# A change to a kernel

A Trainium2 kernel in raw Bass. Each change is traced through the code before it is run; then its result is given, and at the end why.

## The inputs

From the reference program:

~~~python
kernel_name = 'mk_hybrid_d2_jaxref_r8_e9aa1a'
~~~

The reference program's inputs, by name, type and shape:

~~~text
L0_attn_a_x: float32 [8, 512, 128]
L0_attn_a_Wq: float32 [128, 128]
L0_attn_a_bq: float32 [128]
L0_attn_a_Wk: float32 [128, 128]
L0_attn_a_bk: float32 [128]
L0_attn_a_Wv: float32 [128, 128]
L0_attn_a_bv: float32 [128]
L0_attn_a_Wo: float32 [128, 128]
L0_attn_a_bo: float32 [128]
L0_attn_b_W_qkv: float32 [128, 384]
L0_attn_b_u_qkv: float32 [384]
L0_attn_b_sigma_qkv: float32 [1]
L0_attn_b_W_proj: float32 [128, 128]
L0_attn_b_u_proj: float32 [128]
L0_attn_b_sigma_proj: float32 [1]
L0_ffn_Wr: float32 [128, 8]
L0_ffn_W1: float32 [8, 128, 512]
L0_ffn_W2: float32 [8, 512, 128]
L1_attn_a_norm1_w: float32 [128]
L1_attn_a_norm2_w: float32 [128]
L1_attn_a_g_wq: float32 [128, 128]
L1_attn_a_g_kv_down: float32 [128, 32]
L1_attn_a_g_k_up: float32 [32, 32]
L1_attn_a_g_v_up: float32 [32, 32]
L1_attn_a_g_wo: float32 [128, 128]
L1_attn_a_l_wq: float32 [128, 128]
L1_attn_a_l_wk: float32 [128, 32]
L1_attn_a_l_wv: float32 [128, 32]
L1_attn_a_l_wo: float32 [128, 128]
L1_attn_b_Wu: float32 [256, 128]
L1_attn_b_bu: float32 [256]
L1_attn_b_Wv: float32 [256, 128]
L1_attn_b_bv: float32 [256]
L1_attn_b_Wo: float32 [128, 256]
L1_attn_b_bo: float32 [128]
L1_attn_b_zero: float32 [8, 1]
L1_attn_b_pos: float32 [8, 255]
L1_ffn_qweights: int32 [6, 128, 128]
L1_ffn_scales: float32 [6, 128, 8]
L1_ffn_biases: float32 [6, 128]
L1_ffn_lora_a: float32 [6, 32, 128]
L1_ffn_lora_b: float32 [6, 128, 32]
L1_ffn_ln_gamma: float32 [3, 128]
L1_ffn_ln_beta: float32 [3, 128]
~~~

## The kernel

This version passes the check below. Parts that the changes do not touch are left out, as marked.

~~~python
from contextlib import ExitStack
import numpy as np
import concourse.bass as bass
from concourse import mybir
F32 = mybir.dt.float32
BF16 = mybir.dt.bfloat16
FP16 = mybir.dt.float16
I32 = mybir.dt.int32
U32 = mybir.dt.uint32
ALU = mybir.AluOpType
ACT = mybir.ActivationFunctionType
AX = mybir.AxisListType
# ... lines 13 to 16 left out
H, HD = 16, 8
# ... lines 18 to 28 left out
    def at(self, n, c=None):
        c = self.per if c is None else c
        return n * self.per + (self.lead * self.per + c)
class Waited:
    sems = {}
def hold(eng, sem, value):
    eng.wait_ge(sem, value)
    if not isinstance(value, int):
        eng.sem_inc(Waited.sems[str(eng.engine)], 1)
class Pair:
    def __init__(self, sems, per, lead):
        self.sems, self.per, self.lead = sems, per, lead
    def at(self, n, p, c=None):
        c = self.per if c is None else c
        return n * (self.per // 2) + (self.lead * self.per + c - p * (self.per // 2))
class Stage:
    def __init__(self, nc, name):
        self.nc, self.name, self.ctx, self.credits, self.sems = nc, name, ExitStack(), [], []
# ... lines 47 to 51 left out
    def sb(self, name, shape, dt):
        return self.ctx.enter_context(self.nc.sbuf_tensor(f"{self.name}_{name}", shape, dt))
    def counter(self, name, per=1, lead=0):
        self.sems.append(self.ctx.enter_context(self.nc.semaphore(f"{self.name}_{name}")))
        s = Signal(self.sems[-1], per, lead)
# ... lines 57 to 59 left out
    def pair(self, name, per, lead=0):
        s = Pair([self.ctx.enter_context(self.nc.semaphore(f"{self.name}_{name}{p}")) for p in range(2)], per, lead)
        self.sems += s.sems
        for sem in s.sems if lead else []:
            self.credits.append(Signal(sem, per, lead))
        return s
    def clear(self):
        for sem in self.sems:
# ... lines 68 to 87 left out
class Steps:
# ... lines 89 to 95 left out
    def end(self):
        assert self.c == self.counted.per, (self.counted.per, self.c)
class Norm:
# ... lines 99 to 116 left out
    def stats(self, dve, n, p):
# ... lines 118 to 125 left out
        steps.end()
# ... lines 127 to 129 left out
    def powers(self, pool, n, p):
# ... lines 131 to 151 left out
        steps.end()
# ... lines 153 to 199 left out
def linear_attention(nc, k):
    with Stage(nc, "lin") as st:
# ... lines 202 to 205 left out
        QUOT = P + H
# ... lines 207 to 216 left out
        den = st.sb("den", [P, 2, 2, H], F32)
        rden = st.sb("rden", [P, 2, 2, H], F32)
# ... lines 219 to 242 left out
        def walk_woven(eng, body):
            body(0, 0, None, None)
            with eng.Fori(0, B // 2 - 1) as i:
                body(i * 2 + 1, 1, i * 2, 0)
                body(i * 2 + 2, 0, i * 2 + 1, 1)
            body(B - 1, 1, B - 2, 0)
            body(None, None, B - 1, 1)
        @block.scalar
        def _(act):
# ... lines 252 to 260 left out
            def copy_quotients(n, p):
                act.wait_ge(q_turned.sem, q_turned.at(n))
                act.wait_ge(out_ready.sem, out_ready.at(n - 2))
                act.activation(aT[:, p, :], ps_sum, ACT.Copy).then_inc(aT_ready.sem, 1)
            walk(act, front, copy_quotients)
        @block.tensor
        def _(pe):
# ... lines 268 to 300 left out
            def body(n, p, n_back, p_back):
# ... lines 302 to 311 left out
            walk_woven(pe, body)
        @block.vector
        def _(dve):
# ... lines 315 to 320 left out
            def phi_k(n, p, steps):
# ... lines 322 to 328 left out
                steps.end()
# ... lines 330 to 333 left out
            def divide(n, p):
# ... lines 335 to 341 left out
                for b in range(2):
                    ins = dve.tensor_tensor(quot[:, 2 * b:2 * b + 2, :].rearrange("p j (h d) -> p j h d", d=HD),
                                            numden[:, b, :, 0:P].rearrange("p j (h d) -> p j h d", d=HD),
                                            rden[:, b, :, :].unsqueeze(3).to_broadcast([P, 2, H, HD]), ALU.mult)
# ... lines 346 to 350 left out
            def body(n, p, first=False):
                feed.vector(dve, n, p)
                steps = Steps(dve, phi, n)
                if not first:
# ... lines 355 to 364 left out
            body(1, 1, True)
            with dve.Fori(1, B // 2) as i:
                body(i * 2, 0)
                body(i * 2 + 1, 1)
# ... lines 369 to 376 left out
RING = 8
# ... lines 378 to 388 left out
def experts(nc, k, io, name):
    earlier, k.expert_layers = k.expert_layers, k.expert_layers + 1
    with Stage(nc, name) as st:
# ... lines 392 to 434 left out
        loaded = st.counter("loaded")
# ... lines 436 to 450 left out
        left = st.counter("products_left", 1, RING)
# ... lines 452 to 477 left out
        def _(sp):
            st.credit(sp)
            sp.dma_start(W1[:, :, :], io["W1"].rearrange("e h f -> h e f")).then_inc(loaded.sem, 16)
            for e in range(E):
                sp.dma_start(W2[:, e, :].rearrange("f (c h) -> f c h", c=C),
                             io["W2"][e].rearrange("(c f) h -> f c h", c=C)).then_inc(loaded.sem, 16)
# ... lines 484 to 494 left out
            def fetch(g, u):
                at = sp.value_load(tile_of[0:1, bass.ds(step(g, u), 1)], min_val=0, max_val=SORTED_ROWS // P - 1)
                sp.wait_ge(left.sem, left.at(step(g, u - RING)))
# ... lines 498 to 500 left out
            hold(sp, left.sem, left.at(STEPS - 1))
# ... lines 502 to 506 left out
        def _(pool):
# ... lines 508 to 513 left out
            def scatter(n, p, last=None):
# ... lines 515 to 520 left out
                for j in range(T):
                    if last is not None and j == T - 3:
                        gone(*last)
                    for s in range(2):
                        pool.indirect_dma_start(k.sorted_rows, bass.IndirectOffsetOnAxis(target[:, p, s, j:j + 1], 0),
                                                row[:, p, j, s, :], None).then_inc(scattered.sems[p], 16)
            def gone(n, p):
                hold(pool, scattered.sems[p], scattered.at(n, p))
# ... lines 529 to 545 left out
            def confirm(g, u):
                full, _ = sent.of(u)
                hold(pool, full.sem, full.at(g))
                pool.sem_inc(left.sem, 1)
# ... lines 550 to 569 left out
        def _(pe):
# ... lines 571 to 586 left out
            pe.wait_ge(loaded.sem, 16 * (E + 1))
# ... lines 588 to 612 left out
        def _(dve):
            def front(n, p):
                feed.vector(dve, n, p)
            def route(n, p):
# ... lines 617 to 653 left out
                steps.end()
# ... lines 655 to 684 left out
            steps.end()
            dve.wait_ge(loaded.sem, 16 * (E + 1))
# ... lines 687 to 704 left out
def grouped_project(nc, k, name, scratch, stacks, W, rope, norm_of, h):
    HEADS = H + KVH
    with Stage(nc, name) as st:
# ... lines 708 to 737 left out
        at = 2 * rope * 4 * T
# ... lines 739 to 744 left out
        def _(sp):
            st.credit(sp)
            def back(n, p):
                for which, (parts, to) in enumerate(((qparts, scratch.q), (kparts, scratch.k))):
# ... lines 749 to 751 left out
                    for i in range(2):
                        part = dst[HD * i:HD * i + HD].rearrange("d h t -> h d t")
                        sp.dma_start(part, parts[:, p, i, :]).then_inc(sent.sems[p], 16)
                hold(sp, copied.sem, copied.at(n))
                sp.dma_start(scratch.v[bass.ds(n, 1)].rearrange("a p t f -> (a p) t f"), v[:, p, :, :]).then_inc(sent.sems[p], 16)
            walk(sp, lambda n, p: None, back)
            for n in (B - 2, B - 1):
                hold(sp, sent.sems[n % 2], sent.at(n, n % 2))
        @block.gpsimd
        def _(pool):
            norm.setup(pool)
            def back(n, p):
# ... lines 764 to 773 left out
                steps.end()
# ... lines 775 to 781 left out
        def _(act):
            def turned_x(n, p):
                feed.scalar(act, n, p, qkv_ready, qkv_ready.at(n - 2))
            def copies(n, p):
# ... lines 786 to 788 left out
                act.wait_ge(sent.sems[p], sent.at(n - 2, p))
# ... lines 790 to 839 left out
        def _(dve):
# ... lines 841 to 846 left out
            def back(n, p, first=False):
# ... lines 848 to 855 left out
                steps.end()
                if not first:
# ... lines 858 to 870 left out
                steps.end()
# ... lines 872 to 914 left out
class Scratch:
    def __init__(self, nc, name, dt, parts, kv_heads):
        self.dt, self.parts, self.kv_heads = dt, parts, kv_heads
        self.q = nc.dram_tensor(f"{name}_scratch_q", [B, parts * HD, H, S], dt, kind="Internal").ap()
        self.k = nc.dram_tensor(f"{name}_scratch_k", [B, parts * HD, kv_heads, S], dt, kind="Internal").ap()
        self.v = nc.dram_tensor(f"{name}_scratch_v", [B, P, T, kv_heads * HD], F32, kind="Internal").ap()
        self.m = nc.dram_tensor(f"{name}_scratch_m", [B, 3 * H, S], BF16, kind="Internal").ap()
# ... lines 922 to 925 left out
class Stacks:
    def __init__(self, st, parts, kv_heads, dt):
        self.used = parts * (parts + 1) // 2 * HD if parts == 3 else parts * parts * HD
        self.dt, self.kv_heads, self.guard = dt, kv_heads, parts == 3
        self.q = st.sb("qst", [P, 2, H, S], dt)
        self.k = st.sb("kst", [P, 2, kv_heads, S], dt)
        self.vpad = st.sb("vpad", [P, 2, T, H, 32], F32)
    def fill(self, eng, k, filled):
        free = P - self.used
        kw = self.kv_heads * S
        for p in range(2):
            zeros = k.zero_row.bitcast(self.dt)
            eng.dma_start(self.q[self.used:P, p, :, :].rearrange("p h t -> p (h t)"), zeros.to_broadcast([free, H * S])).then_inc(filled.sem, 16)
            rows = [(self.used, P, zeros)]
            if self.guard:
# ... lines 941 to 943 left out
            eng.dma_start(self.vpad[:, p, :, :, :].rearrange("p t h c -> p (t h c)"),
                          k.pad_row.to_broadcast([P, T * H * 32])).then_inc(filled.sem, 16)
        return 16 * 2 * (2 + len(rows))
def soft_project(nc, k, scratch, stacks):
    with Stage(nc, "sproj") as st:
# ... lines 949 to 966 left out
        def _(sp):
            st.credit(sp)
            def front(n, p):
                for which, to in ((0, scratch.q), (1, scratch.k)):
                    hold(sp, high.sem, high.at(n, which + 1))
                    hold(sp, low.sem, low.at(n, which + 1))
                    dst = batch_of(to, n)
                    for i in range(3):
                        part = dst[HD * i:HD * i + HD]
                        sp.dma_start(part.rearrange("d h t -> h d t"), parts[:, p, which, i, :]).then_inc(sent.sems[p], 16)
                hold(sp, v_copied.sem, v_copied.at(n))
                sp.dma_start(scratch.v[bass.ds(n, 1)].rearrange("a p t f -> (a p) t f"), v[:, p, :, :]).then_inc(sent.sems[p], 16)
            walk(sp, front, lambda n, p: None)
            for n in (B - 2, B - 1):
                hold(sp, sent.sems[n % 2], sent.at(n, n % 2))
        @block.gpsimd
        def _(pool):
            norm.setup(pool)
            def front(n, p):
                norm.powers(pool, n + 1, 1 - p)
                hold(pool, sent.sems[p], sent.at(n - 2, p))
                for which in range(2):
                    hold(pool, middle.sem, middle.at(n, which + 1))
                    pool.tensor_tensor(parts[:, p, which, 2, :], rest[:, which, :], parts[:, p, which, 1, :], ALU.subtract).then_inc(low.sem, 1)
            norm.powers(pool, 0, 0)
            walk(pool, front, lambda n, p: None)
        @block.scalar
        def _(act):
            fills = stacks.fill(act, k, filled)
            def back(n, p):
                act.wait_ge(sent.sems[p], sent.at(n - 2, p))
                for which in range(2):
                    act.wait_ge(qk_ready.sem, qk_ready.at(n, which + 1))
                    act.activation(parts[:, p, which, 0, :], ps_qk[which], ACT.Copy).then_inc(high.sem, 1)
                act.wait_ge(v_ready.sem, v_ready.at(n))
                act.activation(v[:, p, :, :], ps_v.rearrange("p (a b) -> p a b", a=T), ACT.Copy).then_inc(v_copied.sem, 1)
                for which in range(2):
                    act.wait_ge(rest_ready.sem, rest_ready.at(n, which + 1))
                    act.activation(parts[:, p, which, 1, :], rest[:, which, :], ACT.Copy).then_inc(middle.sem, 1)
            walk(act, lambda n, p: feed.scalar(act, n, p, v_ready, v_ready.at(n - 2)), back)
            act.wait_ge(filled.sem, fills)
        @block.tensor
        def _(pe):
            def front(n, p):
                feed.tensor(pe, n, p)
                pe.wait_ge(feed.xT_ready.sem, feed.xT_ready.at(n))
                for which in range(2):
                    pe.wait_ge(rest_ready.sem, rest_ready.at(n - 1, which + 1))
                    pe.matmul(ps_qk[which], k.Wqkv_s[:, which * P:(which + 1) * P], feed.xT[:, p, :],
                              start=True, stop=True).then_inc(qk_ready.sem, 1)
                pe.wait_ge(v_copied.sem, v_copied.at(n - 1))
                for j in range(T):
                    ins = pe.matmul(ps_v[:, j * P:(j + 1) * P], feed.xT[:, p, j * P:(j + 1) * P], k.Wqkv_s[:, 2 * P:3 * P],
                                    start=True, stop=True)
                ins.then_inc(v_ready.sem, 1)
            walk(pe, front, lambda n, p: None)
        @block.vector
        def _(dve):
            def back(n, p):
                dve.wait_ge(low.sem, low.at(n - 1))
                for which in range(2):
                    dve.wait_ge(high.sem, high.at(n, which + 1))
                    dve.tensor_tensor(rest[:, which, :], ps_qk[which], parts[:, p, which, 0, :], ALU.subtract).then_inc(rest_ready.sem, 1)
            norm.stats(dve, 0, 0)
            walk(dve, lambda n, p: feed.vector(dve, n, p), back)
CAUSAL = [(0, 0, 512), (1, 512, 384), (3, 896, 128), (2, 1024, 256)]
LOCAL = [(0, 0, P + WIN), (1, P + WIN, P + WIN), (2, 2 * (P + WIN), P + WIN), (3, 512, P)]
CAUSAL_Q = [[(3, 0, 512)], [(2, 512, 384), (0, 896, 128)], [(1, 1024, 256)]]
LOCAL_END = 3 * (P + WIN)
def attend(nc, k, name, scratch, stacks, Wo, guard, local, add_to):
    dt = scratch.dt
    segs = sorted(LOCAL if local else CAUSAL)
    width = S + P if local else 1280
    kvh = scratch.kv_heads
    mask = k.keep_band if local else k.keep_causal
    scale = float(np.float32(HD) ** np.float32(-0.5))
    if scratch.parts == 3:
        q_rows = [(0, 0, 3), (3, 0, 2), (5, 0, 1)]
        k_rows = [(0, 0), (1, 0), (2, 0), (3, 1), (4, 1), (5, 2)]
    else:
        q_rows = [(0, 0, 2), (2, 0, 2)]
        k_rows = [(0, 0), (1, 0), (2, 1), (3, 1)]
    loads = len(q_rows) + len(k_rows) + guard
    HALF = H // 2
    LATER = 4 if guard else 5
    with Stage(nc, name) as st:
        ring = [k.ps[:, 3 * r:3 * r + 3, :].rearrange("p b f -> p (b f)") for r in range(2)]
        exp_ring = [ring[0], ring[0]] if guard else ring
        sums = [k.ps[:, 6, :], k.ps[:, 7, :]]
        turned_max = k.ps[:, 3, :].bitcast(BF16)
        qst, kst, vpad = stacks.q, stacks.k, stacks.vpad
        v = st.sb("v", [P, 2, T, kvh * HD], F32)
        pt = st.sb("pt", [P, 2, 4, width], F32)
        summed = st.sb("summed", [P, 2, S], F32)
        rden = st.sb("rden", [P, 2, T, 8], F32)
        quotient = st.sb("quotient", [P, T, P], F32)
        aT = st.sb("aT", [P, S], F32)
        if guard:
            mx = st.sb("mx", [P, T, H], F32)
            mrest = st.sb("mrest", [P, T, H], F32)
            mparts = st.sb("mparts", [P, T, 3, H], BF16)
            mT = st.sb("mT", [3 * H, S], BF16)
        loaded = [st.pair("loaded", (loads + 1) * 16)] + ([st.pair("second_half_loaded", loads * 16)] if guard else [])
        v_padded = st.counter("v_padded", 4, 2)
        s_ready = st.counter("s_ready", 3 * H)
        max_done = st.counter("max_done", 3 * H, 1)
        m_split = st.counter("m_split", 4)
        m_turned = st.counter("m_turned")
        m_copied = st.counter("m_copied", 1, 1)
        m_stored = st.counter("m_stored", 16, 1)
        m_rows = st.counter("m_rows", 16)
        e_ready = st.counter("e_ready", H, 2)
        exp_done = st.counter("exp_done", H, 1)
        kept = exp_done if guard else st.counter("kept", 2 * H)
        pv_done = st.counter("pv_done", 4, 2)
        drained = st.counter("sums_copied", 2)
        sums_turned = st.counter("sums_turned")
        divided = st.counter("division_steps", 2, 1)
        q_turned = st.counter("quotients_turned")
        a_ready = st.counter("a_ready", 1, 1)
        out_ready = st.counter("out_ready", 1, 1)
        added = st.counter("added", 1, 1)
        block = st.block()
        def batches(eng, body, end=None):
            body(0, 0, True, False)
            with eng.Fori(0, B // 2 - 1) as i:
                body(i * 2 + 1, 1, False, False)
                body(i * 2 + 2, 0, False, False)
            body(B - 1, 1, False, True)
            if end:
                end(B - 1)
        def first_heads(i):
            return range(min(i * H // 13, H), min((i + 1) * H // 13, H))
        @block.sync
        def _(sp):
            st.credit(sp)
            def load(n, p, half=None):
                heads = slice(0, H) if half is None else slice(HALF * half, HALF * (half + 1))
                hold(sp, e_ready.sem, e_ready.at(n - 2, heads.stop))
                sem = loaded[half or 0].sems[p]
                q, kk = batch_of(scratch.q, n), batch_of(scratch.k, n)
                for row, first, count in q_rows:
                    sp.dma_start(qst[HD * row:HD * (row + count), p, heads, :], q[HD * first:HD * (first + count), heads, :]).then_inc(sem, 16)
                for row, part in k_rows:
                    khs = heads if kvh == H else slice(0, kvh)
                    sp.dma_start(kst[HD * row:HD * row + HD, p, khs, :], kk[HD * part:HD * part + HD, khs, :]).then_inc(sem, 16)
                if guard:
                    sp.dma_start(qst[64:67, p, heads, :], k.zeros[:, heads, :]).then_inc(sem, 16)
                if not half:
                    hold(sp, v_padded.sem, v_padded.at(n - 2))
                    sp.dma_start(v[:, p, :, :], scratch.v[bass.ds(n, 1)].rearrange("a p t f -> (a p) t f")).then_inc(sem, 16)
            def maxima(n, p):
                hold(sp, m_copied.sem, m_copied.at(n))
                sp.dma_start(batch_of2(scratch.m, n), mT[:, :]).then_inc(m_stored.sem, 16)
                hold(sp, m_stored.sem, m_stored.at(n))
                hold(sp, s_ready.sem, s_ready.at(n))
                sp.dma_start(qst[64:67, p, :, :], batch_of2(scratch.m, n).rearrange("(a h) t -> a h t", a=3)).then_inc(m_rows.sem, 16)
            if guard:
                for n in range(2):
                    load(n, n, 0)
                    load(n, n, 1)
                maxima(0, 0)
                with sp.Fori(0, B // 2 - 1) as i:
                    for p in range(2):
                        load(i * 2 + (2 + p), p, 0)
                        maxima(i * 2 + (1 + p), 1 - p)
                        load(i * 2 + (2 + p), p, 1)
                maxima(B - 1, 1)
            else:
                load(0, 0)
                load(1, 1)
                with sp.Fori(1, B // 2) as i:
                    load(i * 2, 0)
                    load(i * 2 + 1, 1)
            hold(sp, added.sem, added.at(B - 1))
        @block.gpsimd
        def _(pool):
            def body(n, p, first, last):
                hold(pool, loaded[0].sems[p], loaded[0].at(n, p))
                hold(pool, pv_done.sem, pv_done.at(n - 2))
                for group in range(4):
                    at = 16 * (group % 2)
                    src = v[:, p, :, 32 * group:32 * group + 32] if kvh == H else v[:, p, :, :]
                    pool.tensor_copy(vpad[:, p, :, 4 * group:4 * group + 4, at:at + HD],
                                     src.rearrange("p t (g e) -> p t g e", g=4)).then_inc(v_padded.sem, 1)
            batches(pool, body)
        @block.scalar
        def _(act):
            def copy_quotients(n):
                act.wait_ge(q_turned.sem, q_turned.at(n))
                act.wait_ge(out_ready.sem, out_ready.at(n - 1))
                act.activation(aT[:, :], sums[0], ACT.Copy).then_inc(a_ready.sem, 1)
            def drain(n, which):
                act.wait_ge(pv_done.sem, pv_done.at(n, 2 * which + 2))
                act.activation(summed[:, which, :], sums[which], ACT.Copy).then_inc(drained.sem, 1)
            def body(n, p, first, last):
                for i in range(H):
                    group, g = i // 4, i % 4
                    act.wait_ge(e_ready.sem, e_ready.at(n, i + 1))
                    if g == 0:
                        act.wait_ge(pv_done.sem, pv_done.at(n, group - 1))
                    src, dst = exp_ring[i % 2], pt[:, group % 2, g, :]
                    act.activation(dst, src[:, 0:width], ACT.Exp, scale=scale).then_inc(exp_done.sem, 1)
                    if i == 2 and not first:
                        copy_quotients(n - 1)
                    if i == 12:
                        drain(n, 0)
                drain(n, 1)
            batches(act, body, copy_quotients)
        @block.tensor
        def _(pe):
            def first_scores(n, p, h):
                if h % HALF == 0:
                    half = loaded[h // HALF]
                    pe.wait_ge(half.sems[p], half.at(n, p))
                if h == 0:
                    pe.wait_ge(m_copied.sem, m_copied.at(n - 1))
                for bank, tiles_here in enumerate(CAUSAL_Q):
                    pe.wait_ge(max_done.sem, max_done.at(n, 3 * (h - 1) + bank + 1))
                    for i, at, keys in tiles_here:
                        o = ring[1][:, at:at + keys]
                        pe.matmul(o, qst[:, p, h, i * P:(i + 1) * P], kst[:, p, h, 0:keys], start=True, stop=True)
                        ins = pe.matmul(o[:, keys - P:keys], k.identb, k.causal_q, start=False, stop=True, skip_group_check=True)
                    ins.then_inc(s_ready.sem, 1)
            def turn_maxima(n):
                hold(pe, m_split.sem, m_split.at(n))
                for j in range(T):
                    ins = pe.transpose(turned_max[0:3 * H, j * P:(j + 1) * P], mparts[:, j, :, :].rearrange("p a h -> p (a h)"), k.identb)
                ins.then_inc(m_turned.sem, 1)
            def exponents(n, p, i):
                pe.wait_ge(exp_done.sem, exp_done.at(n, i if guard else i - 1))
                for j, at, w in segs:
                    if local and at + w == LOCAL_END:
                        w = S - at
                    o = exp_ring[i % 2][:, at:at + w]
                    ins = pe.matmul(o, kst[:, p, i if kvh == H else i % 4, j * P:(j + 1) * P], qst[:, p, i, j * P:j * P + w], start=True, stop=True)
                    if guard:
                        ins = pe.matmul(o[:, 0:P], k.identb, k.causal_k, start=False, stop=True, skip_group_check=True)
                ins.then_inc(e_ready.sem, 1)
            def values(n, p, group, piece):
                if piece == 0:
                    pe.wait_ge(kept.sem, kept.at(n, (4 * group + 4) * (1 if guard else 2)))
                if group == piece == 0:
                    pe.wait_ge(v_padded.sem, v_padded.at(n))
                    pe.wait_ge(a_ready.sem, a_ready.at(n - 1))
                    pe.wait_ge(added.sem, added.at(n - 1))
                j, at, w = segs[piece]
                for g in range(G):
                    ins = pe.matmul(sums[group // 2][32 * g:32 * g + 32, j * P:j * P + w],
                                    vpad[:, p, j, 4 * group + g, :], pt[:, group % 2, g, at:at + w],
                                    start=(group % 2 == 0 and j == 0), stop=True, skip_group_check=True)
                if piece == 3:
                    ins.then_inc(pv_done.sem, 1)
            def turn_sums(n):
                pe.wait_ge(drained.sem, drained.at(n))
                for which in range(2):
                    for j in range(T):
                        ins = pe.transpose(sums[which][:, j * P:(j + 1) * P], summed[:, which, j * P:(j + 1) * P], k.ident)
                ins.then_inc(sums_turned.sem, 1)
            def turn_back(n):
                pe.wait_ge(divided.sem, divided.at(n))
                for j in range(T):
                    ins = pe.transpose(sums[0][:, j * P:(j + 1) * P], quotient[:, j, :], k.ident)
                ins.then_inc(q_turned.sem, 1)
            def output(n):
                pe.wait_ge(a_ready.sem, a_ready.at(n))
                for j in range(T):
                    ins = pe.matmul(sums[1][:, j * P:(j + 1) * P], aT[:, j * P:(j + 1) * P], Wo, start=True, stop=True)
                ins.then_inc(out_ready.sem, 1)
            def body(n, p, first, last):
                pe.wait_ge(loaded[0].sems[p], loaded[0].at(n, p))
                if guard:
                    pe.wait_ge(m_rows.sem, m_rows.at(n))
                for i in range(H):
                    exponents(n, p, i)
                    ahead = list(first_heads(i)) if guard and not last else []
                    for h in ahead[0:1]:
                        first_scores(n + 1, 1 - p, h)
                    if not first and i in (0, 2, 3):
                        {0: turn_sums, 2: turn_back, 3: output}[i](n - 1)
                    if i >= LATER:
                        values(n, p, (i - LATER) // 4, (i - LATER) % 4)
                    for h in ahead[1:]:
                        first_scores(n + 1, 1 - p, h)
                    if guard and not last and i == 13:
                        turn_maxima(n + 1)
                for left in range(H - LATER, H):
                    values(n, p, left // 4, left % 4)
            def end(n):
                turn_sums(n)
                turn_back(n)
                output(n)
            if guard:
                for h in range(H):
                    first_scores(0, 0, h)
                turn_maxima(0)
            batches(pe, body, end)
        @block.vector
        def _(dve):
            def maximum(n, h):
                for bank, tiles_here in enumerate(CAUSAL_Q):
                    dve.wait_ge(s_ready.sem, s_ready.at(n, 3 * h + bank + 1))
                    for i, at, keys in tiles_here:
                        ins = dve.tensor_reduce(mx[:, i, h:h + 1], ring[1][:, at:at + keys], AX.X, ALU.max)
                    ins.then_inc(max_done.sem, 1)
            def split_maxima(n):
                steps = Steps(dve, m_split, n)
                dve.wait_ge(max_done.sem, max_done.at(n))
                steps.did(dve.tensor_scalar(mparts[:, :, 0, :], mx[:, :, :], -1.0, None, ALU.mult))
                steps.settle()
                steps.did(dve.scalar_tensor_tensor(mrest[:, :, :], mx[:, :, :], -1.0, mparts[:, :, 0, :], ALU.mult, ALU.subtract))
                steps.settle()
                steps.did(dve.tensor_copy(mparts[:, :, 1, :], mrest[:, :, :]))
                steps.settle()
                steps.did(dve.tensor_tensor(mparts[:, :, 2, :], mrest[:, :, :], mparts[:, :, 1, :], ALU.subtract))
                steps.end()
            def copy_maxima(n):
                dve.wait_ge(m_turned.sem, m_turned.at(n))
                dve.wait_ge(m_stored.sem, m_stored.at(n - 1))
                dve.tensor_copy(mT[:, :], turned_max[0:3 * H, 0:S]).then_inc(m_copied.sem, 1)
            def divide(n):
                dve.wait_ge(sums_turned.sem, sums_turned.at(n))
                both = k.ps[:, 6:8, :].rearrange("p b (t s c) -> p b t s c", t=T, c=16)
                for b in range(2):
                    ins = dve.reciprocal(rden[:, b, :, :], both[:, b, :, :, HD])
                ins.then_inc(divided.sem, 1)
                dve.wait_ge(divided.sem, divided.at(n, 1))
                for b in range(2):
                    ins = dve.tensor_tensor(quotient[:, :, 64 * b:64 * b + 64].rearrange("p t (s d) -> p t s d", d=HD),
                                            both[:, b, :, :, 0:HD], rden[:, b, :, :].unsqueeze(3).to_broadcast([P, T, 8, HD]), ALU.mult)
                ins.then_inc(divided.sem, 1)
            def add(n):
                dve.wait_ge(out_ready.sem, out_ready.at(n))
                for ins in add_to(dve, n, sums[1]):
                    pass
                ins.then_inc(added.sem, 1)
            def keep(n, i):
                dve.wait_ge(exp_done.sem, exp_done.at(n, i + 1))
                e = pt[:, i // 4 % 2, i % 4, :]
                if local:
                    blocks, w, step = 3, P + WIN, P + WIN
                    rest = e[:, S:width].rearrange("p (b c) -> p b c", b=1)
                else:
                    blocks, w, step = 2, P, S
                    rest = e[:, S + 384:S + 384 + 2 * P].rearrange("p (b c) -> p b c", b=2)
                these = e[:, 0:blocks * step].rearrange("p (b c) -> p b c", b=blocks)[:, :, 0:w]
                dve.tensor_tensor(these, these, mask[:, 0:w].unsqueeze(1).to_broadcast([P, blocks, w]), ALU.mult).then_inc(kept.sem, 1)
                b = 1 if local else 2
                dve.tensor_tensor(rest, rest, mask[:, 0:P].unsqueeze(1).to_broadcast([P, b, P]), ALU.mult).then_inc(kept.sem, 1)
            def body(n, p, first, last):
                for i in range(H):
                    if not guard:
                        keep(n, i)
                    ahead = list(first_heads(i)) if guard and not last else []
                    for h in ahead[0:1]:
                        maximum(n + 1, h)
                    if i == 0 and not first:
                        divide(n - 1)
                    if i == 3 and not first:
                        add(n - 1)
                    for h in ahead[1:]:
                        maximum(n + 1, h)
                    if guard and not last and i == 13:
                        split_maxima(n + 1)
                        copy_maxima(n + 1)
            def end(n):
                divide(n)
                add(n)
            if guard:
                for h in range(H):
                    maximum(0, h)
                split_maxima(0)
                copy_maxima(0)
            batches(dve, body, end)
def batch_of2(ap, n):
    return ap[bass.ds(n, 1)].rearrange("a b c -> (a b) c")
def soft_attention(nc, k):
    scratch = Scratch(nc, "soft", BF16, 3, H)
    def add_to(dve, n, product):
        x = k.x[:, tiles(n), :].rearrange("p a b -> p (a b)")
        yield dve.tensor_tensor(x, product, x, ALU.add)
    with Stage(nc, "stacks") as outer:
        stacks = Stacks(outer, 3, H, BF16)
        soft_project(nc, k, scratch, stacks)
        attend(nc, k, "soft", scratch, stacks, k.Wproj_s[:, :], True, False, add_to)
def feed_forward(nc, k, name):
    HALF = B // 2
    UNITS = 3 * HALF
    with Stage(nc, name) as st:
        norm = Norm(st, k.x, 1e-5, "layer")
        bank = [k.ps[:, i, :] for i in range(8)]
        ps_x, ps_z, ps_h = bank[0:2], bank[4:6], bank[6:8]
        ps_y = bank[2:4] + bank[0:2]
        h = st.sb("h", [P, HALF, S], F32)
        z = st.sb("z", [P, 2, T, P], F32)
        yT = st.sb("yT", [P, 2, S], F32)
        sums = st.sb("sums", [P, T, 6], F32)
        mv = st.sb("umv", [P, 2, T, 2], F32)
        pin = st.sb("pin", [P, T], F32)
        rstd = st.sb("urstd", [P, 2, T], F32)
        turned = st.counter("turned", 1, 2)
        h_set = st.counter("h_set", 1, 1)
        first_ready = st.counter("first_ready", UNITS)
        stats = st.counter("unit_stats", 2 * UNITS, 1)
        power = st.counter("unit_power", 2 * UNITS, 1)
        z_ready = st.counter("z_ready", UNITS, 1)
        z_turned = st.counter("z_turned", UNITS, 1)
        gelu_ready = st.counter("gelu_ready", UNITS, 1)
        second_ready = st.counter("second_ready", UNITS, 1)
        h_added = st.counter("h_added", UNITS, 1)
        back_turned = st.counter("back_turned", 1, 1)
        x_added = st.counter("x_added", 1, 2)
        block = st.block()
        @block.sync
        def _(sp):
            st.credit(sp)
        @block.gpsimd
        def _(pool):
            norm.setup(pool)
            with pool.Fori(0, 2) as i:
                for b in range(HALF):
                    norm.powers(pool, i * HALF + b, b % 2)
                for u in range(UNITS):
                    hold(pool, stats.sem, stats.at(i, 2 * u + 2))
                    hold(pool, z_ready.sem, z_ready.at(i, u - 1))
                    hold(pool, power.sem, power.at(i, 2 * u))
                    pool.tensor_scalar(pin[:, :], mv[:, u % 2, :, 1], 1e-5, None, ALU.add).then_inc(power.sem, 1)
                    hold(pool, power.sem, power.at(i, 2 * u + 1))
                    pool.tensor_tensor(rstd[:, u % 2, :], pin[:, :], norm.minus_half[:, :], ALU.pow).then_inc(power.sem, 1)
        @block.scalar
        def _(act):
            with act.Fori(0, 2) as i:
                for b in range(HALF):
                    n = i * HALF + b
                    act.wait_ge(turned.sem, turned.at(n))
                    act.wait_ge(back_turned.sem, back_turned.at(i * HALF, 0))
                    act.activation(h[:, b, :], ps_x[b % 2], ACT.Copy).then_inc(h_set.sem, 1)
                for u in range(UNITS):
                    act.wait_ge(z_turned.sem, z_turned.at(i, u + 1))
                    act.wait_ge(second_ready.sem, second_ready.at(i, u - 1))
# ... lines 1407 to 1491 left out
def token_mixer(nc, k, name="mix"):
    with Stage(nc, name) as st:
# ... lines 1494 to 1510 left out
        exps = st.counter("exponents")
# ... lines 1512 to 1520 left out
        def batches(front, back):
            front(0, 0)
            for n in range(B):
                if n + 1 < B:
                    front(n + 1, (n + 1) % 2)
                back(n, n % 2)
# ... lines 1527 to 1530 left out
        def _(pool):
# ... lines 1532 to 1539 left out
            batches(lambda n, p: norm.powers(pool, n, p), back)
        @block.scalar
        def _(act):
# ... lines 1543 to 1550 left out
            batches(front, lambda n, p: None)
        @block.tensor
        def _(pe):
# ... lines 1554 to 1568 left out
            batches(front, back)
        @block.vector
        def _(dve):
# ... lines 1572 to 1598 left out
            batches(lambda n, p: feed.vector(dve, n, p), back)
# ... lines 1600 to 1602 left out
for _name, _width in [("WqT", P), ("WkvT", 2 * P), ("WoT", P), ("bq", 1), ("Wqkv", 3 * P), ("WqkvT", 3 * P),
# ... lines 1604 to 1609 left out
                      ("ident", P), ("headmask2", P + H), ("keep_causal", P), ("keep_band", P + WIN), ("ones", P), ("iota", E),
# ... lines 1611 to 1619 left out
def setup(nc, k, ctx, io):
    def sb(name, shape, dt):
        return ctx.enter_context(nc.sbuf_tensor(name, shape, dt))
# ... lines 1623 to 1630 left out
    k.before = sb("before", [P, P], BF16)[:, :]
# ... lines 1632 to 1690 left out
    with Stage(nc, "setup") as st:
# ... lines 1692 to 1714 left out
        loaded = st.counter("loaded", 1)
# ... lines 1716 to 1726 left out
        def _(sp):
            sp.dma_start(row[:, :], io["rows"]).then_inc(row_loaded.sem, 16)
            sp.dma_start(pack[:, :], io["pack"]).then_inc(loaded.sem, 16)
            sp.dma_start(p32[:, :], io["p32"]).then_inc(loaded.sem, 16)
            sp.dma_start(q[:, :, :], io["qweights"].rearrange("l o i -> o l i")).then_inc(loaded.sem, 16)
            for tile, name in ((k.identb, "identb"), (k.onesb, "onesb"), (k.causal_q, "causal_q"),
                               (k.causal_k, "causal_k"), (k.before, "before")):
                sp.dma_start(tile, io[name].bitcast(BF16)).then_inc(loaded.sem, 16)
# ... lines 1735 to 1737 left out
            hold(sp, loaded.sem, 16 * 8)
# ... lines 1739 to 1764 left out
        def _(pe):
            pe.wait_ge(loaded.sem, 16 * 8)
# ... lines 1767 to 1797 left out
        def _(dve):
            dve.wait_ge(loaded.sem, 16 * 8)
# ... lines 1800 to 1853 left out
def hybrid_kernel(nc, io, out, stages=None):
    todo = STAGES if stages is None else stages
    k = Kept()
    with ExitStack() as ctx:
        for eng in (nc.sync, nc.gpsimd, nc.vector, nc.tensor):
            Waited.sems[str(eng.engine)] = ctx.enter_context(nc.semaphore(f"waits_{len(Waited.sems)}"))
# ... lines 1860 to 1877 left out
def laid_out(i):
# ... lines 1879 to 1897 left out
    heads = np.array([4 * (i % 4) + i // 4 for i in range(H)])
# ... lines 1899 to 1932 left out
    return {
# ... lines 1934 to 1942 left out
        "zeros": bf(np.zeros((3, H, S))), "zero_row": bf(np.zeros((1, H * S))), "one_row": bf(np.ones((1, H * S))),
# ... lines 1944 to 1965 left out
~~~

## The check

Each version is built for the chip and then run in the instruction-level simulator with its race detector on. The run must end, and the outputs must be finite and agree with the reference within bounds. A version can fail by a data race, a semaphore race, a deadlock, NaN or inf, wrong values, a read of memory that it has not written, or a refusal by the build. The simulator fills memory that was never written with NaN and refuses most reads of bytes that still belong to an earlier tile.

## Change 1, to the kernel above

~~~diff
--- before.py
+++ after.py
@@ -1048,7 +1048,8 @@
         k_rows = [(0, 0), (1, 0), (2, 1), (3, 1)]
     loads = len(q_rows) + len(k_rows) + guard
     HALF = H // 2
-    LATER = 4 if guard else 5
+    LATER = 4 if guard else 7
+    AHEAD = 0 if guard else 2
     with Stage(nc, name) as st:
         ring = [k.ps[:, 3 * r:3 * r + 3, :].rearrange("p b f -> p (b f)") for r in range(2)]
         exp_ring = [ring[0], ring[0]] if guard else ring
@@ -1167,12 +1168,19 @@
                         act.wait_ge(pv_done.sem, pv_done.at(n, group - 1))
                     src, dst = exp_ring[i % 2], pt[:, group % 2, g, :]
                     act.activation(dst, src[:, 0:width], ACT.Exp, scale=scale).then_inc(exp_done.sem, 1)
+                    if i == 0 and not first and not guard:
+                        drain(n - 1, 1)
                     if i == 2 and not first:
                         copy_quotients(n - 1)
                     if i == 12:
                         drain(n, 0)
-                drain(n, 1)
-            batches(act, body, copy_quotients)
+                if guard:
+                    drain(n, 1)
+            def end(n):
+                if not guard:
+                    drain(n, 1)
+                copy_quotients(n)
+            batches(act, body, end)
         @block.tensor
         def _(pe):
             def first_scores(n, p, h):
@@ -1234,23 +1242,28 @@
                     ins = pe.matmul(sums[1][:, j * P:(j + 1) * P], aT[:, j * P:(j + 1) * P], Wo, start=True, stop=True)
                 ins.then_inc(out_ready.sem, 1)
             def body(n, p, first, last):
-                pe.wait_ge(loaded[0].sems[p], loaded[0].at(n, p))
                 if guard:
+                    pe.wait_ge(loaded[0].sems[p], loaded[0].at(n, p))
                     pe.wait_ge(m_rows.sem, m_rows.at(n))
                 for i in range(H):
-                    exponents(n, p, i)
+                    if i + AHEAD < H:
+                        exponents(n, p, i + AHEAD)
+                    elif not last:
+                        if i + AHEAD == H:
+                            pe.wait_ge(loaded[0].sems[1 - p], loaded[0].at(n + 1, 1 - p))
+                        exponents(n + 1, 1 - p, i + AHEAD - H)
                     ahead = list(first_heads(i)) if guard and not last else []
                     for h in ahead[0:1]:
                         first_scores(n + 1, 1 - p, h)
                     if not first and i in (0, 2, 3):
                         {0: turn_sums, 2: turn_back, 3: output}[i](n - 1)
-                    if i >= LATER:
-                        values(n, p, (i - LATER) // 4, (i - LATER) % 4)
+                    if i + AHEAD >= LATER:
+                        values(n, p, (i + AHEAD - LATER) // 4, (i + AHEAD - LATER) % 4)
                     for h in ahead[1:]:
                         first_scores(n + 1, 1 - p, h)
                     if guard and not last and i == 13:
                         turn_maxima(n + 1)
-                for left in range(H - LATER, H):
+                for left in range(H + AHEAD - LATER, H):
                     values(n, p, left // 4, left % 4)
             def end(n):
                 turn_sums(n)
@@ -1260,6 +1273,10 @@
                 for h in range(H):
                     first_scores(0, 0, h)
                 turn_maxima(0)
+            else:
+                pe.wait_ge(loaded[0].sems[0], loaded[0].at(0, 0))
+                for i in range(AHEAD):
+                    exponents(0, 0, i)
             batches(pe, body, end)
         @block.vector
         def _(dve):
~~~

### Trace

1. Hunks in order, no judgement.
- Constants: for guard False, `LATER` goes from 5 to 7 and a new `AHEAD` is 2. For guard True they are 4 and 0.
- ACT: `drain(n - 1, 1)` moves to after head 0 of the next batch when guard is False. A new `end` drains `sums[1]` and then copies quotients. It touches `summed[:, 1]`, bank 7, `pv_done` and `drained`.
- PE body: the `loaded[0]` wait is now under guard. `exponents` runs two heads ahead and crosses into batch n+1, with a wait on `loaded[0].sems[1 - p]`. It touches `qst`, `kst` and `exp_ring` (banks 0-2 and 3-5). `values` is indexed by `i + AHEAD - LATER`, and the tail is `range(H + AHEAD - LATER, H)`.
- PE prologue: without guard it waits for `loaded[0].at(0, 0)` and issues exponents 0 and 1 of batch 0.

2. Guard True: does anything change? `AHEAD` = 0 gives `exponents(n, p, i)` for every i < 16, `values` from i = 4, and a tail of 12..15. The drain after the loop stays under `if guard:`, and `end` only copies quotients. This is the old order, so `soft_attention`, which passes guard True, is unaffected.

3. Guard False: is each values piece issued exactly once? In the loop, i + 2 >= 7 means i = 5..15, which gives indices 0..10. The tail is `range(11, 16)`, giving 11..15. All 16 pieces are issued once and in order. The exponents are heads 0 and 1 in the prologue, 2..15 at i = 0..13, and heads 0 and 1 of n+1 at i = 14 and 15. Coverage is complete.

4. Semaphore values for batch 0. `exp_done = st.counter("exp_done", H, 1)` has per 16, lead 1, so `at(n, c)` = 16n + 16 + c. `pv_done = st.counter("pv_done", 4, 2)` has per 4, lead 2, so `at(n, c)` = 4n + 8 + c. The crediting code is left out, but the form of `at` implies starting credits of 16 and 8. With those, `at(0, 0)` means that nothing of batch 0 is needed yet.

5. Prologue and first trips on PE. Exponents 0 and 1 wait for 15 and 16, both met by the credit. At i = 0, `exponents(0, 0, 2)` waits for 17, which is head 0 exponentiated; ACT does that once `e_ready` counts one. Head 2 goes to `exp_ring[0]`, which head 0 has left. At i = 5, `exponents(0, 0, 7)` waits for 16 + 6 = 22, so heads 0..5 must be done. ACT head 4 has g == 0 and group 1, and waits for `pv_done.at(0, 0)` = 8, the credit. This is met. Then `values(0, 0, 0, 0)` waits for `kept` of 8 steps, heads 0..3, which DVE supplies as ACT finishes them. Trips 0..5 go through.

6. Middle trips, with the deeper lag: does ACT ever need a values piece that PE issues only after a wait on ACT?
- i = 6: exponents 8 waits for 16 + 7 = 23, heads 0..6. Then `values` index 1.
- i = 7: exponents 9 waits for 24, heads 0..7. Then `values` index 2.
- i = 8: exponents 10 waits for 16 + 9 = 25, so heads 0..8 must be done. Only after that comes `values` index 10 - 7 = 3, which is group 0, piece 3, and carries `ins.then_inc(pv_done.sem, 1)`.

7. ACT at head 8: group = 2, g = 0. It executes `act.wait_ge(pv_done.sem, pv_done.at(n, group - 1))`, which for batch 0 is 8 + 1 = 9. The credit is 8, and the ninth count comes only from `if piece == 3:` of group 0. PE issues that piece at i = 8, behind `exponents(0, 0, 10)`. That call waits for `exp_done` = 25, and the 25th count is the `then_inc(exp_done.sem, 1)` on head 8's activation. ACT has 24 and is stopped in front of that activation.

8. Is the cycle real, or could an engine pass it? The wait stands on PE's stream before the matmuls of head 10, and values index 3 follows on the same stream. The Trainium skill states that matmuls start and complete in program order, and that only a weight load may be pulled ahead. A pulled weight load increments nothing here. ScalarE is strict FIFO in the same notes. DVE's `keep(0, 8)` waits for `exp_done` = 25 as well, so it cannot help. Pool and SP do not increment either semaphore in this stage; both only wait on `pv_done`, `e_ready` or `loaded`.

9. Could the credit assumption hide a way out? The two dependencies are physical as well. Head 8 writes `pt[:, 0, 0, :]`, which group 0's values read, and head 10 writes `exp_ring[0]`, which head 8's activation must read first. If the `pv_done` credit exceeded 8, the old waits would not protect that pt slot. The version before the change fits the same numbers. It issued values index 3 at i = 8, after `exponents(n, p, 8)`, which needs only `exp_done` 16 + 7 = 23, heads 0..6. There, head 8's wait for 9 was reachable. Now the score head beside index 3 is 10 rather than 8, and with a two-slot ring that demands head 8.

10. Remaining places. The moved drain waits for `pv_done.at(n-1, 4)`, and all values of n-1 precede body n on PE. `turn_sums(n-1)` at i = 0 needs `drained` twice, and ACT drains right after head 0, whose scores PE issued at the end of the previous body. Exponents 2 needs only head 0. There is no cycle at that seam. For the new read of batch n+1's `qst` and `kst`, the wait on `loaded[0].sems[1 - p]` comes before exponents 0 of n+1. SP's `load(n + 1)` waits for `e_ready.at(n - 1, 16)` and `v_padded` of n-1, both earlier work. The tail of `values(n)` uses `vpad[:, p]`, and Pool's fill of n+2 waits for `pv_done.at(n)`. These close.

11. Is the guard False path run? `k.keep_band`, `kvh` other than H, and `grouped_project` show such attention stages, but their `attend` calls and the stage list are left out. If one is run, its first batch meets the cycle at i = 8. Nothing depends on timing.

12. Weighing. No unordered access was found before the stop: ring reuse is covered by `exp_done`, and the pt slots by `pv_done`. The certain fault is the cycle of steps 6 and 7: PE waits for `exp_done` 25 before head 10, ACT waits for `pv_done` 9 before head 8, and each increment sits behind the other's wait. The forecast is a deadlock in the first batch of a non-guard attention stage.

Verdict before the run: it deadlocks (chance of passing: 3 in 100).

### Result

The version deadlocked.

~~~text
DeadlockException: Deadlock detected!
simulate(): machine quiescent with 56 timeline(s) still parked — deadlock:
  core 0 I-11942: parked on SemWait { wait: SyncWait { sync_type: semaphore, id: 176, ant_name: Some("latent_e_ready"), wait_mode: sem_ge_reg, wait_value: None, wait_reg: Some("SP_tmp_11939") }, receive_overhead_ns: 0 }
  core 0 I-12056: parked on SemWait { wait: SyncWait { sync_type: semaphore, id: 126, ant_name: Some("latent_loaded0"), wait_mode: sem_ge_reg, wait_value: None, wait_reg: Some("Pool_tmp_12053") }, receive_overhead_ns: 8 }
  core 0 I-12097: parked on SemWait { wait: SyncWait { sync_type: semaphore, id: 173, ant_name: Some("latent_pv_done"), wait_mode: sem_ge_imm, wait_value: Some(9), wait_reg: None }, receive_overhead_ns: 8 }
  core 0 I-12426: parked on SemWait { wait: SyncWait { sync_type: semaphore, id: 175, ant_name: Some("latent_exp_done"), wait_mode: sem_ge_imm, wait_value: Some(25), wait_reg: None }, receive_overhead_ns: 29 }
[cut]
~~~

## Trying a fix

Step 7 found this cycle. The message gives `latent_pv_done` 9 as one immediate wait, ACT's before head 8, and `latent_exp_done` 25 as another, PE's before head 10. With the two-slot ring and the two-group `pt` kept, a repair must issue values index 3 before head 10's scores; `LATER` 7 puts it one trip late.

~~~diff
--- before.py
+++ after.py
@@ -1049,5 +1049,5 @@
     loads = len(q_rows) + len(k_rows) + guard
     HALF = H // 2
-    LATER = 4 if guard else 7
+    LATER = 4 if guard else 6
     AHEAD = 0 if guard else 2
     with Stage(nc, name) as st:
~~~

Index 3 moves to i = 7, beside head 9, which needs only heads 0 to 7. Index 7 falls at i = 11 before head 14, and index 11 at i = 15. The tail becomes 12 to 15, so all 16 pieces remain. Piece 0 at i = 4 needs heads 0 to 3 and the previous `added`, which `output` at i = 3 permits. The remaining risk is an ordering fault at the batch seam that the deadlock hid; none was found there. Chance of passing: 92 in 100.

The patched version passed the check.

The run confirms that, with `LATER` at 6, the non-guard stage ends in the simulator with accepted outputs; it was not run on a chip. The patch cures the fault by issuing `values` pieces 0 to 10 one trip earlier and piece 11 at i = 15 instead of after the loop; pieces 12 to 15 stay after the loop. It adds no wait. The scores running two heads ahead across the batch seam and the moved drain stay. What it gives up is one head of the lag of 7. No other printed place needs mending.

## Why change 1 failed

Without `guard`, `values` index 3 follows `exponents` of head `LATER` + 3, whichever of 0 and 2 `AHEAD` is. That head needs heads up to `LATER` + 1 exponentiated, while ACT can do only heads 0..7 before group 0 is finished, so `LATER` can be at most 6. The rule comes from the code: a wait must not stand on its own queue ahead of the work that enables its increment. The old 5 kept one head to spare. A chip would hang too, by the queue orders of step 8.

The trace in hindsight. Steps 6 and 7 decided it.

Step 8 is false in "both only wait on `pv_done`, `e_ready` or `loaded`": SP also holds on `v_padded` and `added`. Its "Pool and SP do not increment either semaphore in this stage" also leaves out the starting credits of step 4, which the printed `st.credit(sp)` puts on SP; the body of `credit` is left out. The cycle stands, because the credits are already in the counts of 8 and 16, and neither engine supplies the ninth `pv_done` or the 25th `exp_done`.

Step 4 rested on left-out credit code, and step 11 on left-out `attend` calls. The parked values fit the credits of 8 and 16, and the `latent_` names settle that a non-guard stage runs. The failing run stopped in batch 0, before the seam and load ordering that step 10 closed. The patched version keeps both, and its run passed over them.

To carry over. When a software pipeline's lag is deepened over a two-slot ring and a two-group buffer, find the score head issued just before each group's last `values` piece. Check that its ring wait does not need an exponential that itself waits for that piece; running further ahead does not help if the lag grows equally.
